# A change to a kernel

A Trainium2 kernel in raw Bass for eight cores. Each change is traced through the code before it is run; then its result is given, and at the end why.

## The inputs

The reference program's inputs, by name, type and shape, before any split over the cores:

~~~text
x: float32 [32, 256, 256]
ctx_1024: float32 [32, 256, 256]
itok_BxS2_4_31999: int32 [32, 256]
ctxb_2048x64: float32 [32, 256, 64]
L0_xattn_A: float32 [64, 64]
L0_xattn_Bmat: float32 [256, 64]
L0_xattn_Cmat: float32 [64, 256]
L0_xattn_W_in: float32 [256, 256]
L0_xattn_b_in: float32 [256]
L0_xattn_W_qkv: float32 [768, 256]
L0_xattn_b_qkv: float32 [768]
L0_xattn_W_o: float32 [256, 256]
L0_xattn_b_o: float32 [256]
L0_xattn_W_prog: float32 [256, 64]
L0_xattn_b_prog: float32 [256]
L0_xattn_g1: float32 [256]
L0_xattn_beta1: float32 [256]
L0_xattn_g2: float32 [256]
L0_xattn_beta2: float32 [256]
~~~

## The kernel

This version passes the check below. Parts that the changes do not touch are left out, as marked.

~~~python
from contextlib import ExitStack
import concourse.bass as bass
from concourse import mybir
F32 = mybir.dt.float32
F32R = mybir.dt.float32r
ALU = mybir.AluOpType
ACT = mybir.ActivationFunctionType
AX = mybir.AxisListType
P = 128
EPS = 1e-5
CORES = 8
def xattn_seq_kernel(nc, x, ctx_in, probs, wkvT, wqT, vectors, pack, rows, wprog, out):
    B, T, H = x.shape
    PR = probs.shape[2]
    S = PR
    HD = 32
    NH = H // HD
    NG = H // P
    NJ = P // HD
    NC = T // P
    SCALE = float(HD) ** -0.5
    TO = P // B
    NK = T // TO
    HV = HD + 1
    NS = 3
    TE = 24
    assert TO == 32 and 2 * S == P and pack.shape[1] == 2 * NG * H + NG * S + H + S
    stack = ExitStack()
    with stack:
        def sb(name, shape, dt=F32):
            return stack.enter_context(nc.sbuf_tensor(name, shape, dt))
        def sem(name):
            return stack.enter_context(nc.semaphore(name))
        def sems(name, n):
            return [sem(f"{name}{i}") for i in range(n)]
# ... lines 36 to 46 left out
        wprogT = sb("wprogT", [PR, H])
        prob_in = sb("prob_in", [P, NK, PR])
        prob_part = sb("prob_part", [P, PR])
        prob_meanT = sb("prob_meanT", [PR, B, TO])
# ... lines 51 to 68 left out
        kT = [sb(f"kT{i}", [P, NG, T]) for i in range(B)]
        v_aug = sb("v_aug", [P, B, NC, NH, HV])
        neg_max = sb("neg_max", [P, NG, NC, P])
        neg_maxT = [sb(f"neg_maxT{i}", [P, NG, T], F32R) for i in range(2)]
        probs_exp = [sb(f"probs_exp{i}", [P, NH, NC, T]) for i in range(B)]
        first_max = sb("first_max", [P, NG])
        first_bias = sb("first_bias", [P, NG])
        first_rows = sb("first_rows", [P, NG, T])
        first_probs = sb("first_probs", [P, NG, NC, P])
        resid = sb("resid", [P, NK, H])
        rinv = sb("rinv", [P, NH])
# ... lines 80 to 88 left out
        out_sb = sb("out_sb", [P, 2, H])
        yu = sb("yu", [P, NK, B, TO])
        late_yu = sb("late_yu", [P, B, TO - TE])
        late_select = sb("late_select", [P, B, TO - TE])
        def state(t):
            return late_yu[:, :, t - (T - TO + TE)] if t >= T - TO + TE else yu[:, t // TO, :, t % TO]
        unit = [stack.enter_context(nc.psum_tensor(f"unit{i}", [P, 4, T], F32)) for i in range(NS)]
        bank = [stack.enter_context(nc.psum_tensor(f"bank{i}", [P, 2, T], F32)) for i in range(2)]
        flat0 = bank[0][:].rearrange("p a b -> p (a b)")
        values_v = flat0[:, 0:NH * HV].rearrange("p (h d) -> p h d", d=HV)
        u_bank = bank[1][S:P, 1, 0:P]
        turn_bank = bank[1][:, 0, :].rearrange("p (g t) -> p g t", g=NG)
        y_bank = [bank[1][:, 1, :]] + [unit[2][:, 2, :]] * (NK - 1)
        z_bank = unit[0][0:S, 0, 0:B]
        out_bank = [unit[1][:, 2 * i, :] for i in range(2)]
        late_mod = bank[1][:, 0, :]
        late_bu = unit[2][S:P, 2, 0:1]
        clock_bank = unit[2][P - HD:P, 0:2].rearrange("p a b -> p (a b)")
        consts_pool = sem("consts_pool")
        consts_dve = sem("consts_dve")
        ones_done = sem("ones_done")
        v_ones = sem("v_ones")
        c_loaded = sems("c_loaded", B)
        c_first = sems("c_first", NC)
        c_second_half = sem("c_second_half")
        x_second_half = sem("x_second_half")
        x_loaded = sems("x_loaded", B)
        vecs_in = sem("vecs_in")
        wk_in = sem("wk_in")
        wv_in = sem("wv_in")
        wq_in = sem("wq_in")
# ... lines 120 to 125 left out
        x_stat = sems("x_stat", B)
        c_moments = sems("c_moments", B)
        x_moments = sems("x_moments", B)
        c_rstd = sems("c_rstd", B)
        x_rstd = sems("x_rstd", B)
        c_normed = sems("c_normed", B)
        x_normed = sems("x_normed", B)
        cT_psum = sem("cT_psum")
        xT_psum = sem("xT_psum")
        k_psum = sem("k_psum")
        q_psum = sem("q_psum")
        v_psum = sem("v_psum")
        turned_psum = sem("turned_psum")
        setup_psum = sem("setup_psum")
        probs_summed = sem("probs_summed")
        sel_zero = sem("sel_zero")
        cT_done = sem("cT_done")
        xT_done = sem("xT_done")
        k_done = sem("k_done")
        q_done = sem("q_done")
        v_done = sem("v_done")
        turned_done = sem("turned_done")
        setup_done = sem("setup_done")
        score_psum = sems("score_psum", 2)
        max_done = sem("max_done")
        logit_psum = sems("logit_psum", 2)
        exp_done = sem("exp_done")
        first_psum = sem("first_psum")
        first_max_done = sem("first_max_done")
        first_bias_done = sem("first_bias_done")
        first_exp = sem("first_exp")
# ... lines 157 to 168 left out
        y_psum = sem("y_psum")
        x1_done = sem("x1_done")
        dve_stat2 = sem("dve_stat2")
        dve_mv2 = sem("dve_mv2")
# ... lines 173 to 189 left out
        def wait(eng, s, value):
            if value > 0:
                eng.wait_ge(s, value)
# ... lines 193 to 195 left out
        def unit_number(what, s, g, u):
            return 2 * pairs.index((what, s, g)) + u
        def unit_of(what, s, g, u):
            return unit[unit_number(what, s, g, u) % NS]
        singles = [("context", 0), ("keys", 0), ("x", 0), ("values", 0), ("context", 1), ("queries", 0), ("x", 1), ("keys", 1),
# ... lines 201 to 204 left out
        def bank_number(what, n):
            i = singles.index((what, n))
            if i < singles.index(("queries", 3)):
                return i % 2
            return 1 if what in ("first", "firstT", "setup") or (what, n) == ("turned", 5) else 0
        def bank_of(what, n):
            return bank[bank_number(what, n)]
        def bank_before(what, n):
            i = singles.index((what, n))
            same = [one for one in singles[:i] if bank_number(*one) == bank_number(what, n)]
            return same[-1] if same else None
        def single_read(what, n):
            return {"context": (cT_done, n + 1), "x": (xT_done, n + 1), "keys": (k_done, n + 1), "queries": (q_done, n + 1),
                    "values": (v_done, n + 1), "turned": (turned_done, n + 1), "setup": (setup_done, n + 1),
                    "first": (first_exp, 1), "firstT": (firstT_done, 1),
                    "first values": (o_done, 1)}[what]
# ... lines 221 to 224 left out
        def _(sp):
            def load_c(b):
                sp.dma_start(c_in[:, b], ctx_in[b].rearrange("(c p) h -> p c h", p=P)).then_inc(c_loaded[b], 16)
            def load_x(b):
                sp.dma_start(x_in[:, b], x[b].rearrange("(c p) h -> p c h", p=P)).then_inc(x_loaded[b], 16)
# ... lines 230 to 240 left out
            sp.dma_start(prob_in[:], probs.rearrange("b (k t) s -> (b k) t s", k=TO)).then_inc(progs_in, 16)
            sp.dma_start(wprogT[:], wprog).then_inc(progs_in, 16)
            sp.dma_start(row_in[:], rows.unsqueeze(0).broadcast_to([P, 2, H])).then_inc(rows_in, 16)
            for b in range(B):
# ... lines 245 to 258 left out
        def _(pool):
# ... lines 260 to 265 left out
            def deviations(b, first, moments, done):
                pool.wait_ge(moments, 1)
                pool.tensor_tensor(rstd1[:, b, first:first + 2], rstd1[:, b, first:first + 2], minus_half[:], ALU.pow)\
                    .then_inc(done, 1)
            def normalise(src, b, first, rstd, done):
                pool.wait_ge(rstd, 1)
                for c in range(NC):
                    m = first + c
                    last = pool.tensor_scalar(src[:, b, c], src[:, b, c], mv1[:, b, m, 0:1], rstd1[:, b, m:m + 1],
                                              ALU.subtract, ALU.mult)
                last.then_inc(done, 1)
# ... lines 277 to 296 left out
            for k in range(NK):
# ... lines 298 to 300 left out
                if k == 0:
                    pool.wait_ge(setup_done, 3)
                pool.tensor_tensor(resid[:, k], resid[:, k], mod[:], ALU.add).then_inc(base_done, 1)
        @block.scalar
        def _(act):
            act.dma_start(c_in[:, 0, 1], ctx_in[0, P:T]).then_inc(c_first[1], 16)
            act.dma_start(vecs[:], vectors).then_inc(vecs_in, 16)
            act.wait_ge(consts_dve, 2)
            act.activation(table_seed[:, 0:1], table_seed[:, 1:2], ACT.Exp)
            def context(b):
                act.wait_ge(vecs_in, 16)
                act.wait_ge(cT_psum, b + 1)
                for k in range(NG if b else 1):
                    last = act.activation(cnT[b % 2][:, k], bank_of("context", b)[:, k], ACT.Identity,
                                          scale=g1[:, k:k + 1], bias=beta1[:, k:k + 1])
                last.then_inc(cT_done, 1)
            def states(b):
                act.wait_ge(xT_psum, b + 1)
                for k in range(NG if b else 1):
                    last = act.activation(xnT[b % 2][:, k], bank_of("x", b)[:, k], ACT.Identity,
                                          scale=g1[:, k:k + 1], bias=beta1[:, k:k + 1])
                last.then_inc(xT_done, 1)
            def keys(b):
                act.wait_ge(k_psum, b + 1)
                for g in range(NG):
                    last = act.activation(kT[b][:, g], bank_of("keys", b)[:, g], ACT.Identity, bias=bk[:, g:g + 1])
                last.then_inc(k_done, 1)
            def queries(b):
                act.wait_ge(q_psum, b + 1)
                for g in range(NG):
                    last = act.activation(qT[b][:, g], bank_of("queries", b)[:, g], ACT.Identity, bias=bq[:, g:g + 1])
                last.then_inc(q_done, 1)
            def keep_values(b):
                act.wait_ge(v_psum, b + 1)
                act.wait_ge(v_ones, 1)
                for c in range(NC):
                    last = act.activation(v_aug[:, b, c, :, 0:HD],
                                          bank_of("values", b)[:, c].rearrange("p (h d) -> p h d", d=HD), ACT.Identity)
                last.then_inc(v_done, 1)
            def exponentials(s, g, u):
                act.wait_ge(logit_psum[u], 2 * (2 * s + g) + 2)
                act.activation(probs_exp[s][:, NJ * g + 2 * u:NJ * g + 2 * u + 2].rearrange("p j c t -> p (j c) t"),
                               unit_of("logits", s, g, u)[:], ACT.Exp, scale=SCALE).then_inc(exp_done, 1)
            def keep_maxima(s, g):
                act.wait_ge(turned_psum, 2 * s + g + 1)
                act.activation(neg_maxT[s % 2][:, g], bank_of("turned", 2 * s + g)[:, 0], ACT.Identity).then_inc(turned_done, 1)
            def turn_first():
                act.wait_ge(oT_psum, 1)
                for g in range(NG):
                    last = act.activation(oT_first[:, g], turn_bank[:, g], ACT.Identity, bias=bv[:, g:g + 1])
                last.then_inc(oT_done, 1)
            def first_exponentials():
                act.wait_ge(first_bias_done, 1)
                for g in range(NG):
                    last = act.activation(first_rows[:, g], bank_of("first", B - 1)[:, g], ACT.Exp,
                                          scale=SCALE, bias=first_bias[:, g:g + 1])
                last.then_inc(first_exp, 1)
            def keep_first():
                act.wait_ge(firstT_psum, 1)
                act.activation(first_probs[:].rearrange("p g c t -> p (g c) t"),
                               bank_of("firstT", B - 1)[:].rearrange("p a (c t) -> p (a c) t", t=P), ACT.Identity)\
                    .then_inc(firstT_done, 1)
# ... lines 363 to 370 left out
            queries(1)
            exponentials(0, 0, 0)
            context(2)
            keep_values(1)
            exponentials(0, 0, 1)
            states(2)
            keys(2)
            exponentials(0, 1, 0)
            context(3)
            queries(2)
            exponentials(0, 1, 1)
            keep_values(2)
            states(3)
            exponentials(1, 0, 0)
            keys(3)
            exponentials(1, 0, 1)
            queries(3)
            exponentials(1, 1, 0)
            exponentials(1, 1, 1)
            first_exponentials()
            keep_values(3)
            exponentials(2, 0, 0)
            exponentials(2, 0, 1)
            keep_first()
            exponentials(2, 1, 0)
            exponentials(2, 1, 1)
            turn_first()
            keep_maxima(3, 0)
            for g in range(NG):
                for u in range(2):
                    exponentials(3, g, u)
            for t in range(1, T):
                act.wait_ge(z_ready, t)
                act.activation(state(t)[0:S], z_bank, ACT.Silu).then_inc(y_ready, 1)
        @block.vector
        def _(dve):
            dve.memset(minus_half[:], -0.5).then_inc(consts_dve, 1)
            dve.memset(table_seed[:], 0.0).then_inc(consts_dve, 1)
            dve.memset(ones[:], 1.0).then_inc(consts_dve, 1)
            dve.memset(sel_batch[:], 0.0).then_inc(sel_zero, 1)
            dve.wait_ge(sel_zero, 1)
            for b in range(B):
                dve.memset(sel_batch[TO * b:TO * b + TO, b:b + 1], 1.0 / T).then_inc(sel_zero, 1)
            dve.memset(v_aug[:, :, :, :, HD:HV], 1.0).then_inc(v_ones, 1)
            dve.memset(yu[0:S, 0, :, 0:1], 0.0).then_inc(y_ready, 1)
            dve.wait_ge(consts_dve, 3)
            dve.tensor_copy(ones_r[:], ones[:]).then_inc(ones_done, 1)
            def statistics(src, b, first, loaded, stat, moments):
                for c in range(NC):
                    dve.wait_ge(loaded[c % len(loaded)], 16)
                    ins = dve.bn_stats(stat1[:, b, first + c], src[:, b, c])
                ins.then_inc(stat, 1)
                dve.wait_ge(stat, 1)
                for c in range(NC):
                    ins = dve.bn_aggr(mv1[:, b, first + c], stat1[:, b, first + c])
                ins.then_inc(stat, 1)
                dve.wait_ge(stat, 2)
                dve.tensor_scalar(rstd1[:, b, first:first + 2], mv1[:, b, first:first + 2, 1], EPS, None, ALU.add)\
                    .then_inc(moments, 1)
            def context_statistics(b):
                statistics(c_in, b, 2, [c_loaded[b]] if b else c_first, c_stat[b], c_moments[b])
            def state_statistics(b):
                statistics(x_in, b, 0, [x_loaded[b]], x_stat[b], x_moments[b])
            def maximum(s, g, u):
                dve.wait_ge(score_psum[u], 2 * (2 * s + g) + 2)
                dve.wait_ge(consts_pool, 3)
                dve.tensor_reduce(neg_max[:, g, :, 2 * HD * u:2 * HD * u + 2 * HD:HD].rearrange("p c j -> p j c"),
                                  unit_of("scores", s, g, u)[:].rearrange("p (j c) t -> p j c t", c=NC),
                                  AX.X, ALU.max, negate=True).then_inc(max_done, 1)
            def keep_maxima(s, g):
                dve.wait_ge(turned_psum, 2 * s + g + 1)
                dve.tensor_copy(neg_maxT[s % 2][:, g], bank_of("turned", 2 * s + g)[:, 0]).then_inc(turned_done, 1)
            def normalise(src, b, first, rstd, done):
                dve.wait_ge(rstd, 1)
                for c in range(NC):
                    m = first + c
                    dve.tensor_scalar(src[:, b, c], src[:, b, c], mv1[:, b, m, 0:1], rstd1[:, b, m:m + 1],
                                      ALU.subtract, ALU.mult).then_inc(done, 1)
# ... lines 449 to 454 left out
            dve.wait_ge(cT_psum, 1)
            dve.tensor_scalar(cnT[0][:, 1], unit[0][:, 0], g1[:, 1:2], beta1[:, 1:2], ALU.mult, ALU.add)\
                .then_inc(c_second_half, 1)
            normalise(x_in, 0, 0, x_rstd[0], x_normed[0])
            context_statistics(1)
            dve.wait_ge(xT_psum, 1)
            dve.tensor_scalar(xnT[0][:, 1], unit[1][:, 0], g1[:, 1:2], beta1[:, 1:2], ALU.mult, ALU.add)\
                .then_inc(x_second_half, 1)
            normalise(c_in, 1, 2, c_rstd[1], c_normed[1])
# ... lines 464 to 466 left out
            def divide_first():
                dve.wait_ge(o_psum, 2)
                dve.reciprocal(rinv[:], values_v[:, :, HD]).then_inc(dve_rinv, 1)
                dve.wait_ge(dve_rinv, 1)
                dve.tensor_tensor(o_sb[:], values_v[:, :, 0:HD], rinv[:].unsqueeze(2).broadcast_to([P, NH, HD]),
                                  ALU.mult).then_inc(o_done, 1)
            def divide(k):
                dve.wait_ge(later_psum, B * k)
                dve.reciprocal(rinv[:], values_v[:, :, HD]).then_inc(later_rinv, 1)
                dve.wait_ge(later_rinv, k)
                dve.tensor_tensor(o_sb[:], values_v[:, :, 0:HD], rinv[:].unsqueeze(2).broadcast_to([P, NH, HD]),
                                  ALU.mult).then_inc(later_o_done, 1)
            def keep_turned(k):
                dve.wait_ge(laterT_psum, NJ * k)
                dve.tensor_tensor(oT[:], turn_bank, bv.unsqueeze(2).broadcast_to([P, NG, P]), ALU.add).then_inc(laterT_done, 1)
            def setup_input():
                dve.wait_ge(setup_psum, 1)
                nat = bank_of("setup", 0)[:, 0, 0:NG * S].rearrange("p (k s) -> p k s", k=NG)
                for k in range(NG):
                    dve.tensor_scalar(wu[:, k], nat[:, k], g2[:, k:k + 1], None, ALU.mult)
                dve.tensor_copy(wu_raw[:], nat)
                dve.tensor_copy(prob_meanT[:], bank_of("setup", 0)[0:PR, 1, 0:B].unsqueeze(2).broadcast_to([PR, B, TO]))\
                    .then_inc(setup_done, 1)
            def setup_shift():
                dve.wait_ge(setup_psum, 3)
                dve.tensor_copy(bu[S:P, :], late_bu).then_inc(setup_done, 1)
            def setup_rows():
                dve.wait_ge(setup_psum, 2)
                dve.wait_ge(rows_in, 16)
                dve.tensor_tensor(mod[:], late_mod, row_in[:, 1], ALU.add).then_inc(setup_done, 1)
            def first_maximum():
                dve.wait_ge(first_psum, NJ)
                dve.tensor_reduce(first_max[:], bank_of("first", B - 1)[:], AX.X, ALU.max, negate=True)\
                    .then_inc(first_max_done, 1)
                dve.wait_ge(first_max_done, 1)
                dve.tensor_scalar(first_bias[:], first_max[:], SCALE, None, ALU.mult).then_inc(first_bias_done, 1)
            maximum(0, 0, 0)
            maximum(0, 0, 1)
            state_statistics(2)
            maximum(0, 1, 0)
            keep_maxima(0, 0)
            maximum(0, 1, 1)
            context_statistics(3)
            keep_maxima(0, 1)
            state_statistics(3)
            maximum(1, 0, 0)
            maximum(1, 0, 1)
            keep_maxima(1, 0)
            maximum(1, 1, 0)
            maximum(1, 1, 1)
            keep_maxima(1, 1)
            maximum(2, 0, 0)
            maximum(2, 0, 1)
            first_maximum()
            keep_maxima(2, 0)
            maximum(2, 1, 0)
            maximum(2, 1, 1)
            keep_maxima(2, 1)
            setup_input()
            maximum(3, 0, 0)
            divide_first()
            maximum(3, 0, 1)
            maximum(3, 1, 0)
            maximum(3, 1, 1)
            def make_rows(k):
                dve.wait_ge(y_psum, B * (k + 1))
                dve.wait_ge(resid_pre, 1)
                dve.tensor_tensor(resid[:, k], y_bank[k], resid[:, k], ALU.add).then_inc(x1_done, 1)
                dve.wait_ge(x1_done, k + 1)
                dve.bn_stats(stat2[:], resid[:, k]).then_inc(dve_stat2, 1)
                dve.wait_ge(dve_stat2, k + 1)
                dve.bn_aggr(mv2[:], stat2[:]).then_inc(dve_mv2, 1)
                dve.wait_ge(dve_mv2, k + 1)
                dve.tensor_scalar(nmean2[:], mv2[:, 0:1], -1.0, None, ALU.mult)
                dve.tensor_scalar(rstd2[:], mv2[:, 1:2], EPS, None, ALU.add).then_inc(stats2_done, 1)
                if k == 0:
                    keep_maxima(B - 1, 1)
                dve.wait_ge(pool_pow2, k + 1)
                dve.tensor_scalar(xn2[:], resid[:, k], nmean2[:], rstd2[:], ALU.add, ALU.mult).then_inc(norm2_done, 1)
            def make_input(k):
                if k == 0:
                    setup_rows()
                dve.wait_ge(x2T_psum, NJ * (k + 1))
                dve.tensor_copy(xn2T[:], turn_bank).then_inc(x2T_done, 1)
                if k == 0:
                    setup_shift()
                    dve.wait_ge(setup_done, 3)
                dve.wait_ge(u_psum, 2 * (k + 1))
                shifted = dve.tensor_scalar(yu[S:P, k].rearrange("p b t -> p (b t)"), u_bank, bu[S:P, :], None, ALU.add)
                if k == NK - 1:
                    shifted = dve.tensor_scalar(late_yu[S:P], u_bank.rearrange("p (b t) -> p b t", b=B)[:, :, TE:TO],
                                                bu[S:P, :], None, ALU.add)
                shifted.then_inc(u_done, 1)
            def output(k):
                dve.wait_ge(out_psum, B * (k + 1))
                dve.wait_ge(base_done, k + 1)
                wait(dve, stored[k % 2], 16 * (k // 2))
                dve.tensor_tensor(out_sb[:, k % 2], out_bank[k % 2], resid[:, k], ALU.add).then_inc(out_done, 1)
            make_rows(0)
            make_input(0)
            divide(1)
            for k in range(1, NK):
                if k > 1:
                    output(k - 2)
                keep_turned(k)
                make_rows(k)
                make_input(k)
                if k < NK - 1:
                    divide(k + 1)
            output(NK - 2)
            dve.wait_ge(early_psum, B)
            dve.wait_ge(base_done, NK)
            dve.wait_ge(stored[1], 16 * (NK // 2 - 1))
            dve.tensor_tensor(out_sb[:, 1], out_bank[1], resid[:, NK - 1], ALU.add).then_inc(early_done, 1)
            dve.wait_ge(stored[0], 16 * (NK // 2))
            for n, (cols, src) in enumerate(last_parts):
                dve.wait_ge(out_psum, B * (NK - 1) + n + 1)
                dve.tensor_copy(out_sb[0:late_rows, 0, cols], src).then_inc(out_done, 1)
        @block.tensor
        def _(pe):
            def raise_clock(n):
                for _ in range(n):
                    pe.matmul(unit[2][:, 0, 0:P], ident[:], ident[:], start=True, stop=True)
            def take_bank(what, n):
                if bank_before(what, n):
                    pe.wait_ge(*single_read(*bank_before(what, n)))
                return bank_of(what, n)
            def take_unit(what, s, g, u):
                i = unit_number(what, s, g, u)
                if i >= NS:
                    before, s1, g1_ = pairs[(i - NS) // 2]
                    pe.wait_ge(max_done if before == "scores" else exp_done, 4 * s1 + 2 * g1_ + (i - NS) % 2 + 1)
            def take_units(what, s, g):
                for u in range(2):
                    take_unit(what, s, g, u)
            def transposes(src, b, halves, normed, by_block):
                for c in range(NC):
                    pe.wait_ge(normed, c + 1 if by_block else 1)
                    for k in range(NG):
                        last = pe.transpose(halves[k][:, P * c:P * c + P], src[:, b, c, P * k:P * k + P], ident[:])
                return last
            def context_transposed(b):
                dst = take_bank("context", b)
                halves = [dst[:, 0], unit[0][:, 0] if b == 0 else dst[:, 1]]
                transposes(c_in, b, halves, c_normed[b], b < 2).then_inc(cT_psum, 1)
            def x_transposed(b):
                dst = take_bank("x", b)
                halves = [dst[:, 0], unit[1][:, 0] if b == 0 else dst[:, 1]]
                transposes(x_in, b, halves, x_normed[b], b < 2).then_inc(xT_psum, 1)
            def keys(b):
                pe.wait_ge(wk_in, 16)
                pe.wait_ge(cT_done, b + 1)
                if b == 0:
                    pe.wait_ge(c_second_half, 1)
                dst = take_bank("keys", b)
                for g in range(NG):
                    for k in range(NG):
                        last = pe.matmul(dst[:, g], wkv[:, k, P * g:P * g + P], cnT[b % 2][:, k],
                                         start=(k == 0), stop=(k == NG - 1))
                last.then_inc(k_psum, 1)
            def queries(b):
                pe.wait_ge(wq_in, 16)
                pe.wait_ge(xT_done, b + 1)
                if b == 0:
                    pe.wait_ge(x_second_half, 1)
                dst = take_bank("queries", b)
                for g in range(NG):
                    for k in range(NG):
                        last = pe.matmul(dst[:, g], wq[:, k, P * g:P * g + P], xnT[b % 2][:, k],
                                         start=(k == 0), stop=(k == NG - 1))
                last.then_inc(q_psum, 1)
            def project_values(b):
                pe.wait_ge(wv_in, 16)
                dst = take_bank("values", b)
                for c in range(NC):
                    for k in range(NG):
                        last = pe.matmul(dst[:, c], cnT[b % 2][:, k, P * c:P * c + P], wkv[:, k, H:2 * H],
                                         start=(k == 0), stop=(k == NG - 1))
                last.then_inc(v_psum, 1)
            def head_rows(j):
                return slice(HD * j, HD * j + HD)
            def scores(s, g):
                pe.wait_ge(k_done, s + 1)
                pe.wait_ge(q_done, s + 1)
                take_units("scores", s, g)
                for c in range(NC):
                    for j in range(NJ):
                        prod = pe.matmul(unit_of("scores", s, g, j // 2)[:, 2 * (j % 2) + c],
                                         qT[s][head_rows(j), g, P * c:P * c + P], kT[s][head_rows(j), g],
                                         start=True, stop=True, tile_position=(HD * j, 0))
                        if c == NC - 1:
                            prod.then_inc(score_psum[j // 2], 1)
            def maxima(s, g):
                pe.wait_ge(max_done, 4 * s + 2 * g + 2)
                dst = take_bank("turned", 2 * s + g)
                for c in range(NC):
                    last = pe.transpose(dst[:, 0, P * c:P * c + P], neg_max[:, g, c], ident[:])
                last.then_inc(turned_psum, 1)
            def logits(s, g):
                pe.wait_ge(turned_done, 2 * s + g + 1)
                pe.wait_ge(ones_done, 1)
                if (s, g) == (B - 1, NG - 1):
                    for u in range(2):
                        take_unit("logits", s, g, u)
                        logits_of(s, g, [2 * u, 2 * u + 1])
                else:
                    take_units("logits", s, g)
                    logits_of(s, g, range(NJ))
            def logits_of(s, g, heads):
                for c in range(NC):
                    for j in heads:
                        pe.matmul(unit_of("logits", s, g, j // 2)[:, 2 * (j % 2) + c],
                                  kT[s][head_rows(j), g, P * c:P * c + P], qT[s][head_rows(j), g],
                                  start=True, stop=False, tile_position=(HD * j, 0))
                    for j in heads:
                        prod = pe.matmul(unit_of("logits", s, g, j // 2)[:, 2 * (j % 2) + c],
                                         ones_r[head_rows(j)], neg_maxT[s % 2][head_rows(j), g],
                                         start=False, stop=True, tile_position=(HD * j, 0))
                        if c == NC - 1:
                            prod.then_inc(logit_psum[j // 2], 1)
            def setup_input():
                dst = take_bank("setup", 0)
                pe.wait_ge(pack_in, 16)
                for k in range(NG):
                    for m in range(NG):
                        pe.matmul(dst[:, 0, S * k:S * k + S], win_nat[:, m, P * k:P * k + P], bmat[:, m],
                                  start=(m == 0), stop=(m == NG - 1))
                pe.wait_ge(probs_summed, 3)
                pe.wait_ge(sel_zero, 1 + B)
                pe.matmul(dst[0:PR, 1, 0:B], prob_part[:], sel_batch[:], start=True, stop=True).then_inc(setup_psum, 1)
            def setup_rows():
                pe.wait_ge(setup_done, 1)
                pe.wait_ge(x1_done, 1)
                pe.matmul(late_mod, prob_meanT[:].rearrange("p b t -> p (b t)"), wprogT[:], start=True, stop=True)\
                    .then_inc(setup_psum, 1)
            def setup_shift():
                pe.wait_ge(exp_done, 4 * (B - 1) + 2)
                for k in range(NG):
                    pe.matmul(late_bu, wu_raw[:, k], beta2[:, k:k + 1], start=(k == 0), stop=False)
                for m in range(NG):
                    last = pe.matmul(late_bu, bmat[:, m], b_in[:, m:m + 1], start=False, stop=(m == NG - 1))
                last.then_inc(setup_psum, 1)
            def first_scores():
                e = B - 1
                pe.wait_ge(k_done, e + 1)
                pe.wait_ge(q_done, e + 1)
                dst = take_bank("first", e)
                for g in range(NG):
                    for j in range(NJ):
                        prod = pe.matmul(dst[head_rows(j), g], qT[e][head_rows(j), g, 0:TO], kT[e][head_rows(j), g],
                                         start=True, stop=True, tile_position=(HD * j, HD * j))
                        if g == NG - 1:
                            prod.then_inc(first_psum, 1)
            def first_transposed():
                pe.wait_ge(first_exp, 1)
                dst = take_bank("firstT", B - 1)
                for g in range(NG):
                    for c in range(NC):
                        last = pe.transpose(dst[:, g, P * c:P * c + P], first_rows[:, g, P * c:P * c + P], ident[:])
                last.then_inc(firstT_psum, 1)
            def values_first(first):
                for h in range(NH):
                    g, j = divmod(h, NJ)
                    for c in range(NC):
                        for b in (first, first + 1):
                            if b == B - 1:
                                weights = first_probs[:, g, c, TO * j:TO * j + TO]
                            else:
                                weights = probs_exp[b][:, h, c, 0:TO]
                            last = pe.matmul(values_v[TO * b:TO * b + TO, h], weights, v_aug[:, b, c, h],
                                             start=(c == 0), stop=(c == NC - 1), tile_position=(0, TO * b))
                last.then_inc(o_psum, 1)
            def values(k, b, h, c):
                prod = pe.matmul(values_v[TO * b:TO * b + TO, h], probs_exp[b][:, h, c, TO * k:TO * k + TO],
                                 v_aug[:, b, c, h], start=(c == 0), stop=(c == NC - 1), tile_position=(0, TO * b))
                if h == NH - 1 and c == NC - 1:
                    prod.then_inc(later_psum, 1)
            def two_batches(k, first, heads):
                for h in heads:
                    for c in range(NC):
                        for b in (first, first + 1):
                            values(k, b, h, c)
            def half_head(k, n):
                if n == 0:
                    pe.wait_ge(later_o_done, k - 1)
                for b in range(B):
                    values(k, b, n // NC, n % NC)
            def out_transposed():
                pe.wait_ge(o_done, 1)
                for g in range(NG):
                    last = pe.transpose(turn_bank[:, g], o_sb[:].rearrange("p h d -> p (h d)")[:, P * g:P * g + P],
                                        ident[:])
                last.then_inc(oT_psum, 1)
            def first_project(part):
                cols, g = slice(H // 2 * (part // 2), H // 2 * (part // 2) + H // 2), part % 2
                if part == 0:
                    pe.wait_ge(oT_done, 1)
                prod = pe.matmul(y_bank[0][:, cols], oT_first[:, g], woT[:, g, cols], start=(g == 0), stop=(g == NG - 1))
                if part == 3:
                    prod.then_inc(y_psum, B)
            def first_norm_transposed():
                pe.wait_ge(norm2_done, 1)
                for g in range(NG):
                    last = pe.transpose(turn_bank[:, g], xn2[:, P * g:P * g + P], ident[:])
                last.then_inc(x2T_psum, NJ)
            def scan_input(k, g):
                if g == 0:
                    pe.wait_ge(x2T_done, k + 1)
                for i in range(2):
                    prod = pe.matmul(u_bank[HD * i:HD * i + HD], wu[:, g, HD * i:HD * i + HD], xn2T[:, g],
                                     start=(g == 0), stop=(g == NG - 1), tile_position=(0, S + HD * i))
                    if g == NG - 1:
                        prod.then_inc(u_psum, 1)
            def early_output(n):
                if n == 0:
                    pe.wait_ge(out_done, NK - 2)
                cols = slice(H // 2 * n, H // 2 * n + H // 2)
                for b in range(B):
                    prod = pe.matmul(out_bank[1][TO * b:TO * b + TE, cols], yu[:, NK - 1, b, 0:TE], c2[:, cols],
                                     start=True, stop=True, tile_position=(0, TO * b))
                    if n == 1:
                        prod.then_inc(early_psum, 1)
            def late_base():
                pe.wait_ge(base_done, NK)
                pe.wait_ge(select_done, 1)
                for cols, dst in last_parts:
                    pe.matmul(dst, late_select[:].rearrange("p b t -> p (b t)"), resid[:, NK - 1, cols], start=True, stop=False)
            def keep_clock_tiled(columns):
                pe.matmul(clock_bank[:, 0:columns], aT2[:, 0:HD], woT[:, 0, 0:columns], start=True, stop=True,
                          tile_position=(0, P - HD))
            def turned(src, g, done):
                for i in range(NJ):
                    at = P * g + HD * i
                    prod = pe.matmul(turn_bank[HD * i:HD * i + HD, g], src[:, at:at + HD], ident[:],
                                     start=True, stop=True, tile_position=(0, HD * i))
                    if g == NG - 1:
                        prod.then_inc(done, 1)
            def o_turned(k, g):
                if g == 0:
                    pe.wait_ge(later_o_done, k)
                    pe.wait_ge(u_done, k)
                turned(o_sb[:].rearrange("p h d -> p (h d)"), g, laterT_psum)
            def norm_turned(k, g):
                if g == 0:
                    pe.wait_ge(norm2_done, k + 1)
                turned(xn2[:], g, x2T_psum)
            def project(k, part):
                n, g = divmod(part, 2)
                if part == 0:
                    pe.wait_ge(laterT_done, k)
                cols = slice(H // 2 * n, H // 2 * n + H // 2)
                for b in range(B):
                    prod = pe.matmul(y_bank[k][TO * b:TO * b + TO, cols], oT[:, g, TO * b:TO * b + TO], woT[:, g, cols],
                                     start=(g == 0), stop=(g == NG - 1), tile_position=(0, TO * b))
                    if part == 3:
                        prod.then_inc(y_psum, 1)
            def output(k, n):
                if n == 0:
                    wait(pe, out_done, k - 1)
                cols = slice(H // 2 * n, H // 2 * n + H // 2)
                for b in range(B):
                    prod = pe.matmul(out_bank[k % 2][TO * b:TO * b + TO, cols], yu[:, k, b], c2[:, cols],
                                     start=True, stop=True, tile_position=(0, TO * b))
                    if n == 1:
                        prod.then_inc(out_psum, 1)
            pe.wait_ge(consts_pool, 2)
            raise_clock(13)
            context_transposed(0)
            raise_clock(3)
            keys(0)
            x_transposed(0)
            project_values(0)
            context_transposed(1)
            queries(0)
            x_transposed(1)
# ... lines 842 to 845 left out
            queries(1)
            logits(0, 0)
            context_transposed(2)
            project_values(1)
# ... lines 850 to 852 left out
            keys(2)
            logits(0, 1)
            context_transposed(3)
            queries(2)
# ... lines 857 to 859 left out
            x_transposed(3)
            logits(1, 0)
            keys(3)
            maxima(1, 1)
            scores(2, 0)
            queries(3)
            logits(1, 1)
            first_scores()
            maxima(2, 0)
            scores(2, 1)
            project_values(3)
            logits(2, 0)
            maxima(2, 1)
            take_bank("first values", 0)
            pe.wait_ge(exp_done, 8)
            pe.wait_ge(v_done, B)
            values_first(0)
            first_transposed()
            logits(2, 1)
            setup_input()
            scores(3, 0)
            pe.wait_ge(exp_done, 12)
            pe.wait_ge(firstT_done, 1)
            values_first(2)
            scores(3, 1)
            pe.wait_ge(setup_done, 1)
            out_transposed()
            maxima(3, 0)
            for part in range(4):
                first_project(part)
            logits(3, 0)
            maxima(3, 1)
            setup_rows()
            logits(3, 1)
            pe.wait_ge(setup_done, 2)
            first_norm_transposed()
            setup_shift()
            two_batches(1, 0, range(0, 3))
            scan_input(0, 0)
            scan_input(0, 1)
            two_batches(1, 0, range(3, 8))
            pe.wait_ge(exp_done, 4 * B)
            def values_beside(k, parts):
                for n in parts:
                    half_head(k, n)
                keep_clock_tiled(192 if len(parts) < 2 else 160)
            def beside_step_first(at):
                parts = {10: 0, 13: 1, 18: 2, 19: 3, 20: 4, 21: 5, 22: 6, 23: 7, 24: 8, 25: 9, 28: 10, 31: 11}
                if 1 <= at < 9:
                    two_batches(1, 2, [at - 1])
                    keep_clock_tiled(160)
                elif at in (11, 12):
                    o_turned(1, at - 11)
                    keep_clock_tiled(96)
                elif 14 <= at < 18:
                    project(1, at - 14)
                    keep_clock_tiled(96)
                elif at in (26, 27):
                    norm_turned(1, at - 26)
                    keep_clock_tiled(96)
                elif at in (29, 30):
                    scan_input(1, at - 29)
                    keep_clock_tiled(96)
                elif at in parts:
                    values_beside(2, [parts[at]])
                else:
                    keep_clock_tiled(240)
            def beside_step_second(at):
                parts = {13: 0, 14: 1, 15: 2, 16: 3, 17: 4, 18: 5, 19: 6, 20: 7, 23: 8, 26: 9, 27: 10, 28: 11, 29: 12, 30: 13}
                if at < 4:
                    values_beside(2, [12 + at])
                elif at in (4, 5):
                    output(0, at - 4)
                    keep_clock_tiled(96)
                elif at in (6, 7):
                    o_turned(2, at - 6)
                    keep_clock_tiled(96)
                elif 9 <= at < 13:
                    project(2, at - 9)
                    keep_clock_tiled(96)
                elif at in (21, 22):
                    norm_turned(2, at - 21)
                    keep_clock_tiled(96)
                elif at in (24, 25):
                    scan_input(2, at - 24)
                    keep_clock_tiled(96)
                elif at in parts:
                    values_beside(3, [parts[at]])
                elif at == 31:
                    values_beside(3, [14, 15])
                else:
                    keep_clock_tiled(240)
            def beside_step(k, at):
                parts = {10: 0, 11: 1, 12: 2, 13: 3, 14: 4, 15: 5, 16: 6, 17: 7,
                         20: 8, 21: 9, 24: 10, 25: 11, 26: 12, 27: 13, 28: 14, 29: 15}
                if at in (1, 2):
                    output(k - 2, at - 1)
                    keep_clock_tiled(96)
                elif k < NK and at in (3, 4):
                    o_turned(k, at - 3)
                    keep_clock_tiled(96)
                elif k < NK and 6 <= at < 10:
                    project(k, at - 6)
                    keep_clock_tiled(96)
                elif k < NK and at in (18, 19):
                    norm_turned(k, at - 18)
                    keep_clock_tiled(96)
# ... lines 967 to 994 left out
            for cols, dst in last_parts:
                pe.matmul(dst, late_yu[:].rearrange("p b t -> p (b t)"), c2[:, cols], start=False, stop=True).then_inc(out_psum, 1)
_BATCHED = ["x", "ctx_1024", "ctxb_2048x64"]
def kernel(**inputs):
# ... lines 999 to 1004 left out
    H = w["W_o"].shape[0]
    def halves(a):
        return a.reshape(2, 128, a.shape[1]).transpose(1, 0, 2)
    def column(v):
        return v.reshape(2, 128).T
# ... lines 1010 to 1025 left out
        for core in range(CORES):
# ... lines 1027 to 1029 left out
        for core in range(CORES):
            maps[core][f"in_{name}"] = a
    for name in _BATCHED + list(shared):
        one = maps[0][f"in_{name}"]
        args.append(nc.dram_tensor(f"in_{name}", one.shape, mb.dt.from_np(one.dtype), kind="ExternalInput").ap())
    out = nc.dram_tensor("out_0", (share,) + given["x"].shape[1:], mb.dt.float32, kind="ExternalOutput").ap()
# ... lines 1036 to 1039 left out
~~~

## The check

Each version is built for the chip and then run in the instruction-level simulator with its race detector on. The run must end, and the outputs must be finite and agree with the reference within bounds. A version can fail by a data race, a semaphore race, a deadlock, NaN or inf, wrong values, a read of memory that it has not written, or a refusal by the build. The simulator fills memory that was never written with NaN and refuses most reads of bytes that still belong to an earlier tile.

## Change 1, to the kernel above

~~~diff
--- before.py
+++ after.py
@@ -101,7 +101,7 @@
         y_bank = [bank[1][:, 1, :]] + [unit[2][:, 2, :]] * (NK - 1)
         z_bank = unit[0][0:S, 0, 0:B]
         out_bank = [unit[1][:, 2 * i, :] for i in range(2)]
-        late_mod = bank[1][:, 0, :]
+        late_mod = unit[1][:, 2, :]
         late_bu = unit[2][S:P, 2, 0:1]
         clock_bank = unit[2][P - HD:P, 0:2].rearrange("p a b -> p (a b)")
         consts_pool = sem("consts_pool")
@@ -138,6 +138,7 @@
         turned_psum = sem("turned_psum")
         setup_psum = sem("setup_psum")
         probs_summed = sem("probs_summed")
+        half_logits = sem("half_logits")
         sel_zero = sem("sel_zero")
         cT_done = sem("cT_done")
         xT_done = sem("xT_done")
@@ -341,6 +342,15 @@
                 act.wait_ge(logit_psum[u], 2 * (2 * s + g) + 2)
                 act.activation(probs_exp[s][:, NJ * g + 2 * u:NJ * g + 2 * u + 2].rearrange("p j c t -> p (j c) t"),
                                unit_of("logits", s, g, u)[:], ACT.Exp, scale=SCALE).then_inc(exp_done, 1)
+            def exponentials_by_halves(s, g):
+                v = unit_of("logits", s, g, 0)[:].rearrange("p (j c) t -> p j c t", c=NC)
+                for c in range(NC):
+                    if c == 0:
+                        act.wait_ge(half_logits, 2)
+                    else:
+                        act.wait_ge(logit_psum[0], 2 * (2 * s + g) + 2)
+                    last = act.activation(probs_exp[s][:, NJ * g:NJ * g + 2, c], v[:, :, c], ACT.Exp, scale=SCALE)
+                last.then_inc(exp_done, 1)
             def keep_maxima(s, g):
                 act.wait_ge(turned_psum, 2 * s + g + 1)
                 act.activation(neg_maxT[s % 2][:, g], bank_of("turned", 2 * s + g)[:, 0], ACT.Identity).then_inc(turned_done, 1)
@@ -396,9 +406,10 @@
             exponentials(2, 1, 1)
             turn_first()
             keep_maxima(3, 0)
-            for g in range(NG):
-                for u in range(2):
-                    exponentials(3, g, u)
+            exponentials_by_halves(3, 0)
+            exponentials(3, 0, 1)
+            for u in range(2):
+                exponentials(3, 1, u)
             for t in range(1, T):
                 act.wait_ge(z_ready, t)
                 act.activation(state(t)[0:S], z_bank, ACT.Silu).then_inc(y_ready, 1)
@@ -488,10 +499,10 @@
                 dve.tensor_copy(prob_meanT[:], bank_of("setup", 0)[0:PR, 1, 0:B].unsqueeze(2).broadcast_to([PR, B, TO]))\
                     .then_inc(setup_done, 1)
             def setup_shift():
-                dve.wait_ge(setup_psum, 3)
+                dve.wait_ge(setup_psum, 2)
                 dve.tensor_copy(bu[S:P, :], late_bu).then_inc(setup_done, 1)
             def setup_rows():
-                dve.wait_ge(setup_psum, 2)
+                dve.wait_ge(setup_psum, 2 + B)
                 dve.wait_ge(rows_in, 16)
                 dve.tensor_tensor(mod[:], late_mod, row_in[:, 1], ALU.add).then_inc(setup_done, 1)
             def first_maximum():
@@ -544,13 +555,11 @@
                 dve.wait_ge(pool_pow2, k + 1)
                 dve.tensor_scalar(xn2[:], resid[:, k], nmean2[:], rstd2[:], ALU.add, ALU.mult).then_inc(norm2_done, 1)
             def make_input(k):
-                if k == 0:
-                    setup_rows()
                 dve.wait_ge(x2T_psum, NJ * (k + 1))
                 dve.tensor_copy(xn2T[:], turn_bank).then_inc(x2T_done, 1)
                 if k == 0:
                     setup_shift()
-                    dve.wait_ge(setup_done, 3)
+                    dve.wait_ge(setup_done, 2)
                 dve.wait_ge(u_psum, 2 * (k + 1))
                 shifted = dve.tensor_scalar(yu[S:P, k].rearrange("p b t -> p (b t)"), u_bank, bu[S:P, :], None, ALU.add)
                 if k == NK - 1:
@@ -565,6 +574,7 @@
             make_rows(0)
             make_input(0)
             divide(1)
+            setup_rows()
             for k in range(1, NK):
                 if k > 1:
                     output(k - 2)
@@ -684,6 +694,8 @@
                                          start=False, stop=True, tile_position=(HD * j, 0))
                         if c == NC - 1:
                             prod.then_inc(logit_psum[j // 2], 1)
+                        elif (s, g) == (B - 1, 0) and j < 2:
+                            prod.then_inc(half_logits, 1)
             def setup_input():
                 dst = take_bank("setup", 0)
                 pe.wait_ge(pack_in, 16)
@@ -694,11 +706,13 @@
                 pe.wait_ge(probs_summed, 3)
                 pe.wait_ge(sel_zero, 1 + B)
                 pe.matmul(dst[0:PR, 1, 0:B], prob_part[:], sel_batch[:], start=True, stop=True).then_inc(setup_psum, 1)
-            def setup_rows():
-                pe.wait_ge(setup_done, 1)
-                pe.wait_ge(x1_done, 1)
-                pe.matmul(late_mod, prob_meanT[:].rearrange("p b t -> p (b t)"), wprogT[:], start=True, stop=True)\
-                    .then_inc(setup_psum, 1)
+            def setup_rows(n):
+                cols = slice(H // 2 * n, H // 2 * n + H // 2)
+                for b in range(B):
+                    prod = pe.matmul(late_mod[TO * b:TO * b + TO, cols], prob_meanT[:, b], wprogT[:, cols],
+                                     start=True, stop=True, tile_position=(0, TO * b))
+                    if n == 1:
+                        prod.then_inc(setup_psum, 1)
             def setup_shift():
                 pe.wait_ge(exp_done, 4 * (B - 1) + 2)
                 for k in range(NG):
@@ -823,6 +837,7 @@
             def output(k, n):
                 if n == 0:
                     wait(pe, out_done, k - 1)
+                    pe.wait_ge(setup_done, 3)
                 cols = slice(H // 2 * n, H // 2 * n + H // 2)
                 for b in range(B):
                     prod = pe.matmul(out_bank[k % 2][TO * b:TO * b + TO, cols], yu[:, k, b], c2[:, cols],
@@ -889,12 +904,10 @@
                 first_project(part)
             logits(3, 0)
             maxima(3, 1)
-            setup_rows()
+            two_batches(1, 0, range(0, 3))
             logits(3, 1)
-            pe.wait_ge(setup_done, 2)
             first_norm_transposed()
             setup_shift()
-            two_batches(1, 0, range(0, 3))
             scan_input(0, 0)
             scan_input(0, 1)
             two_batches(1, 0, range(3, 8))
@@ -904,10 +917,13 @@
                     half_head(k, n)
                 keep_clock_tiled(192 if len(parts) < 2 else 160)
             def beside_step_first(at):
-                parts = {10: 0, 13: 1, 18: 2, 19: 3, 20: 4, 21: 5, 22: 6, 23: 7, 24: 8, 25: 9, 28: 10, 31: 11}
+                parts = {13: 0, 18: 1, 19: 2, 20: 3, 21: 4, 22: 5, 23: 6, 24: 7, 25: 8, 28: 9}
                 if 1 <= at < 9:
                     two_batches(1, 2, [at - 1])
                     keep_clock_tiled(160)
+                elif at in (9, 10):
+                    setup_rows(at - 9)
+                    keep_clock_tiled(96)
                 elif at in (11, 12):
                     o_turned(1, at - 11)
                     keep_clock_tiled(96)
@@ -922,6 +938,8 @@
                     keep_clock_tiled(96)
                 elif at in parts:
                     values_beside(2, [parts[at]])
+                elif at == 31:
+                    values_beside(2, [10, 11])
                 else:
                     keep_clock_tiled(240)
             def beside_step_second(at):
~~~

### Trace

1. The diff, in order.
- `late_mod` moves from `bank[1][:, 0, :]` to `unit[1][:, 2, :]`, the place of `out_bank[1]`.
- New semaphore `half_logits`.
- New ACT `exponentials_by_halves`, called as (3, 0) in place of `exponentials(3, 0, 0)`.
- DVE `setup_shift` waits for `setup_psum` 2; DVE `setup_rows` waits for 2 + B.
- `make_input(0)` loses `setup_rows` and waits for `setup_done` 2; `setup_rows` comes after `divide(1)`.
- `logits_of` adds increments of `half_logits`.
- PE `setup_rows(n)` becomes column-tiled, without its two waits.
- PE `output` waits for `setup_done` 3.
- In the PE body, `setup_rows()` and `wait_ge(setup_done, 2)` go, and `two_batches(1, 0, range(0, 3))` moves to just before `logits(3, 1)`.
- `beside_step_first` is renumbered.

2. Sizes. `TO == 32` with P = 128 gives B = 4. Loading `ctx_in[0, P:T]` as block 1, and the `first:first + 2` slices, give NC = 2 and T = 256, so NK = 8. The assertion `2 * S == P` gives S = 64. NG = 2 is shown by `reshape(2, 128)`, so H = 256 and NH = 8. A row of 256 fp32 is 1 KiB. A `unit` tensor is 4 KiB per partition, two banks: indices 0 and 1 in one, 2 and 3 in the other. Each `bank[i]` is one PSUM bank.

3. `late_mod`. Do its 256 columns fit, and is the bank free? Index 2 starts the second bank of `unit[1]` and fills half of it. PE runs `wait_ge(exp_done, 4 * B)`, that is 16, before the beside steps, so every exponential has read its unit. The later writer of index 2 is `output(1, 0)`, which now waits for `setup_done` 3, the DVE read of `late_mod`. The first `output` call shown is (0, 0), whose wait also covers later calls. Closed by that line.

4. Setup counts. `setup_psum` gets 1 from `setup_input`, 1 from `setup_shift`, and 4 from `setup_rows(1)`: 2, then 6. DVE waits for 1, 2 and 6. Matmuls complete in program order (the Trainium skill, TensorE page), so 6 covers both column halves. `setup_done` goes 1 (input), 2 (shift), 3 (rows); the pool waits for 3, PE `output` for 3. These agree.

5. Could the new order deadlock? DVE `divide(1)` waits for `later_psum` 4: `two_batches(1, 0, ...)` gives 2 at head 7, and `two_batches(1, 2, [7])` at step 8 gives 2. DVE then waits for `setup_psum` 6, which steps 9 and 10 supply with no wait of their own. Step 11 `o_turned(1, 0)` waits for `later_o_done` 1 and `u_done` 1, both earlier on DVE. No cycle here. Operands: `prob_meanT[:, b]` is [64, 32], `wprogT[:, cols]` is [64, 128], and the output is partitions 32b to 32b+32 with tile position (0, 32b), which matches. `prob_meanT` was written before `setup_done` 1, waited for before `out_transposed`.

6. Parts of k = 2. Steps 13, 18 to 25 and 28 give 0 to 9, step 31 gives 10 and 11, and `beside_step_second` takes 12 to 15. All sixteen appear once. The loop that calls the steps is in lines left out.

7. `exponentials_by_halves(3, 0)`. PE lines: `pe.matmul(unit_of("logits", s, g, j // 2)[:, 2 * (j % 2) + c], ...)`, then for c = 0 `prod.then_inc(half_logits, 1)` with j = 0, 1. The count reaches 2 after both second matmuls of c = 0. ACT then passes `act.wait_ge(half_logits, 2)` and reads `v[:, :, 0]`, indices 0 and 2. Are those bytes final? Yes, j = 0 wrote index 0 and j = 1 wrote index 2, each with its closing matmul. The c = 1 writes go to indices 1 and 3, so bytes do not overlap.

8. Do the banks overlap, though? Index 0 shares a bank with index 1, and index 2 with 3. After the increment for j = 1, PE continues with j = 2, 3 of c = 0 and then c = 1, writing index 1 over all 128 output partitions (`kT` slice of 128 columns). ACT reads 2 × 256 elements of those same banks and quadrants meanwhile. No wait by PE on this ACT read lies between. The Trainium skill's PSUM page states that two engines on one bank × quadrant collide even at disjoint columns, and that the chip does not arbitrate. This is a PSUM bank conflict.

9. The moved `two_batches(1, 0, range(0, 3))`. `values` writes `values_v[TO * b:TO * b + TO, h]`, and `values_v` is `flat0[:, 0:NH * HV]`, `bank[0]`. For b = 0, 1 and h = 0, 1, 2 that is partitions 0 to 63, columns 0 to 98. What does `bank[0]` hold at that point? The preceding call is `maxima(3, 1)`, with `take_bank("turned", 7)`.

10. `bank_number("turned", 7)`: part of `singles` is left out, but `maxima(3, 1)` comes after `queries(3)` in the PE body, so the early branch is not expected; the last line gives bank 1 only for first, firstT, setup and `turned` 5. So `turned` 7 is in `bank[0]`, and its transposes write `dst[:, 0, ...]`, columns 0 to 255, all partitions.

11. Who reads it, and when? DVE in `make_rows(0)`: `keep_maxima(B - 1, 1)` waits for `turned_psum` 8 and copies `bank_of("turned", 7)[:, 0]` to `neg_maxT[1][:, 1]`, then raises `turned_done` to 8. Is there a PE wait for `turned_done` 8 before the moved writes? `values` and `two_batches` contain no wait. The `pe.wait_ge(turned_done, 2 * s + g + 1)` for (3, 1) is at the head of `logits(3, 1)`, which is now after `two_batches`. In the old order both that wait and `norm2_done` 1 in `first_norm_transposed` came first. Nothing else covers it: `take_bank("turned", 7)` concerns the earlier user of the bank.

12. Effect: PE goes from the last transpose into the value matmuls at once, while DVE needs at least the semaphore from that transpose before it can start reading. The writes to columns 0 to 98 and the DVE read are unordered, and in one bank as well. `probs_exp[0]` and `[1]` are complete (`exp_done` 8 was waited for) and `o_done` 1 precedes, so only this read is unprotected.

13. Remaining places. `first_norm_transposed` writes `turn_bank` after `norm2_done` 1, which follows the DVE reads of `y_bank[0]`, and `oT_done` was waited for in `first_project(0)`. `setup_shift` still waits for `exp_done` 14. These close.

14. Weighing. The unordered PE overwrite of `turned` 7 against the DVE copy exists on every schedule and concerns the same bytes. The half-exponentials add a bank conflict that comes slightly earlier in the PE program, during `logits(3, 0)`. Both are of the same class. Wrong values would only be the consequence of the overwrite, and the detector should meet the unordered access first. The forecast is a data race.

Verdict before the run: it fails with a data race (chance of passing: 3 in 100).

### Result

The version failed with a data race.

~~~text
PsumBankConflict: PSUM bank conflict (core 0): Activation READ(unit1) and the earlier PE WRITE(unit1) both use PSUM bank 2, partitions 0-31, and nothing orders them: the earlier instruction is PE instruction #370 and engine Activation is only synchronized with PE instructions through #363.
Prior Instruction I-1709 :  PE Matmult out=[dt.float32@unit1_set+256:[[1024, 128], [1, 256]]] in=[dt.float32r@neg_maxT1_set:[[512, 32], [1, 256]], dt.float32r@ones_r_set:[[128, 32], [1, 128]]] start_tensor_calc=False stop_tensor_calc=True tile_size=(32, 128) tile_position=(0, 0)  update:S[logit_psum0]++1
Current Instruction I-281 : ACT Activation wait:S[half_logits]>=2 out=[dt.float32@probs_exp3_set:[[4096, 128], [512, 2], [1, 256]]] in=[dt.float32@unit1_set:[[1024, 128], [512, 2], [1, 256]], 0, 0.1767766952966369, 0] func=ActivationFunctionType.Exp 
~~~

## Trying a fix

Step 8 found it: ACT I-281 passes `half_logits` 2, covering PE through #363, while PE #370 writes `unit1_set+256`, index 1, in bank 2. Halves must follow heads, one bank each; `logit_psum[0]` already counts them. Steps 9 to 12 need `turned_done` 8 before `two_batches`.

~~~diff
--- before.py
+++ after.py
@@ -139,5 +139,4 @@
         setup_psum = sem("setup_psum")
         probs_summed = sem("probs_summed")
-        half_logits = sem("half_logits")
         sel_zero = sem("sel_zero")
         cT_done = sem("cT_done")
@@ -344,11 +343,8 @@
                                unit_of("logits", s, g, u)[:], ACT.Exp, scale=SCALE).then_inc(exp_done, 1)
             def exponentials_by_halves(s, g):
-                v = unit_of("logits", s, g, 0)[:].rearrange("p (j c) t -> p j c t", c=NC)
-                for c in range(NC):
-                    if c == 0:
-                        act.wait_ge(half_logits, 2)
-                    else:
-                        act.wait_ge(logit_psum[0], 2 * (2 * s + g) + 2)
-                    last = act.activation(probs_exp[s][:, NJ * g:NJ * g + 2, c], v[:, :, c], ACT.Exp, scale=SCALE)
+                v = unit_of("logits", s, g, 0)
+                for j in range(2):
+                    act.wait_ge(logit_psum[0], 2 * (2 * s + g) + j + 1)
+                    last = act.activation(probs_exp[s][:, NJ * g + j], v[:, 2 * j:2 * j + 2], ACT.Exp, scale=SCALE)
                 last.then_inc(exp_done, 1)
             def keep_maxima(s, g):
@@ -695,6 +691,4 @@
                         if c == NC - 1:
                             prod.then_inc(logit_psum[j // 2], 1)
-                        elif (s, g) == (B - 1, 0) and j < 2:
-                            prod.then_inc(half_logits, 1)
             def setup_input():
                 dst = take_bank("setup", 0)
@@ -905,4 +899,5 @@
             logits(3, 0)
             maxima(3, 1)
+            pe.wait_ge(turned_done, 2 * B)
             two_batches(1, 0, range(0, 3))
             logits(3, 1)
~~~

At `logit_psum[0]` 13 head 0 is complete at indices 0 and 1; the remaining PE write to this unit is index 3, in the other bank. Head 1 waits for 14. The wait for `turned_done` 8 orders the DVE copy before the value matmuls; its producers need only earlier PE work, so no cycle appears. The remaining risk is the newly tiled `setup_rows` and the unprinted pool and loop lines. Chance of passing: 85 in 100.

The patched version passed the check.

The pass confirms that the bank conflict is gone (not run on a chip). The patch cures it and gives up ACT's start after c = 0. The `turned_done` wait, not tested alone, keeps the three heads from filling the wait for the copy. "Must follow heads" is too strong: a PE wait for ACT's read would also do. "Need only earlier PE work" is not shown by the printed code: `dve.wait_ge(resid_pre, 1)` also precedes the copy, and its producer is left out.

## Why change 1 failed

The deciding rule is the message's bank-level one, and the Trainium skill's PSUM page states it too: two engines on one bank and quadrant at once collide even at disjoint columns. Before the change, `exponentials(3, 0, 0)` waited for `logit_psum[0]` 14, reached only after both c = 1 closing matmuls into this unit. On a chip harm is likely, since nothing holds PE back: the page reports status 1004 and mostly wrong data for colliding reads.

The trace in hindsight. The forecast of a data race was right, and step 8 decided it. The run reported the bank conflict, which comes earlier in the PE program. Step 10 rested on a partly left-out `singles` list, as it said. The second fault, of steps 9 to 12, stays likely and was not shown by a run; the patched version excludes it by waiting for `turned_done` 8 before `two_batches(1, 0, range(0, 3))`.

To carry over. When a change lets ACT or DVE read part of a PSUM unit earlier, check which bank and quadrant each later matmul writes before PE waits for that read, not only which columns: disjoint columns of one 2 KiB bank still collide in the same 32-partition quadrant.
